# A change to a kernel

A Trainium2 kernel in Tile. Each change is traced through the code before it is run; then its result is given, and at the end why.

## The inputs

From the reference program:

~~~python
kernel_name = 'mk_macaron_d4_jaxref_r8_8adc66'
~~~

The reference program's inputs, by name, type and shape:

~~~text
L0_attn_x: float32 [4, 512, 128]
L0_attn_w_qkv: float32 [384, 128]
L0_attn_w_out: float32 [128, 128]
L0_attn_rel_emb: float32 [129, 8]
L0_ffn_input_patterns: float32 [1024, 128]
L0_ffn_process_input_weights: float32 [512, 1024]
L0_ffn_process_values: float32 [512, 64]
L0_ffn_output_input_weights: float32 [1024, 64]
L0_ffn_output_patterns: float32 [1024, 128]
L1_attn_Wq: float32 [128, 128]
L1_attn_Wk: float32 [128, 128]
L1_attn_Wv: float32 [128, 128]
L1_attn_Wo: float32 [128, 128]
L1_attn_Wb: float32 [128, 16]
L1_attn_bb: float32 [16]
L1_ffn_in_proj_w: float32 [384, 128]
L1_ffn_in_proj_b: float32 [384]
L1_ffn_out_proj_w: float32 [128, 128]
L1_ffn_out_proj_b: float32 [128]
L1_ffn_gate_w: float32 [8, 128]
L1_ffn_gate_b: float32 [8]
L1_ffn_expert_w: float32 [8, 128, 128]
L1_ffn_expert_b: float32 [8, 128]
L1_ffn_ln1_w: float32 [128]
L1_ffn_ln1_b: float32 [128]
L1_ffn_ln2_w: float32 [128]
L1_ffn_ln2_b: float32 [128]
L2_attn_Wqkv: float32 [384, 128]
L2_attn_Wout: float32 [128, 128]
L2_ffn_router_w: float32 [128, 8]
L2_ffn_router_b: float32 [8]
L2_ffn_w1: float32 [8, 128, 1024]
L2_ffn_b1: float32 [8, 1024]
L2_ffn_w2: float32 [8, 512, 128]
L2_ffn_b2: float32 [8, 128]
L3_attn_Wq: float32 [128, 128]
L3_attn_bq: float32 [128]
L3_attn_Wk: float32 [128, 128]
L3_attn_bk: float32 [128]
L3_attn_Wv: float32 [128, 128]
L3_attn_bv: float32 [128]
L3_attn_Wo: float32 [128, 128]
L3_attn_bo: float32 [128]
L3_ffn_wqkv: float32 [2, 128, 1536]
L3_ffn_q_scale: float32 [2, 64]
L3_ffn_k_scale: float32 [2, 64]
L3_ffn_wo: float32 [2, 512, 128]
L3_ffn_ln_g: float32 [2, 128]
L3_ffn_ln_b: float32 [2, 128]
L3_ffn_w1: float32 [2, 128, 682]
L3_ffn_b1: float32 [2, 682]
L3_ffn_w2: float32 [2, 341, 128]
L3_ffn_b2: float32 [2, 128]
~~~

## The kernel

This version passes the check below. Parts that the changes do not touch are left out, as marked.

~~~python
import math
from collections import deque
from contextlib import contextmanager
import numpy as np
import concourse.bass as bass
import concourse.tile as tile
from concourse import mybir
from concourse._compat import with_exitstack
from concourse.bass import ts
from concourse.masks import make_identity
F32, I32 = mybir.dt.float32, mybir.dt.int32
AF = mybir.ActivationFunctionType
ALU = mybir.AluOpType
AX = mybir.AxisListType
P = 128
B, S, D, H, HD = 4, 512, 128, 16, 8
NT = B * S // P
# ... lines 18 to 23 left out
HCH = [(0, 128), (128, 128), (256, HID - 256)]
KI, KP, KO = 128, 64, 128
SLOTS = NT + 7
class Columns:
    def __init__(self, blocks):
        self.at, self.n = {}, 0
        for name, width in blocks:
            self.at[name] = (self.n, self.n + width)
            self.n += width
    def __call__(self, t, name):
        a, b = self.at[name]
        return t[:, a:b]
    def pack(self, parts):
        out = np.zeros((P, self.n), np.float32)
        for name, (a, b) in self.at.items():
# ... lines 39 to 47 left out
W0 = Columns([
    ("ip", 1024), ("piw", 8 * 512), ("pv", 4 * 64), ("oiw", 1024), ("op", 8 * 128),
    ("wqkv", 384), ("wo", 128), ("E", 512),
# ... lines 51 to 78 left out
def tile_macaron(ctx, tc, x_in, const_in, vec_in, w0_in, ws_in, ws3_in, w2f_in, w3_in, out):
    nc = tc.nc
    pool = lambda name, **kw: tc.tile_pool(name=name, bufs=1, **kw)
    keep = ctx.enter_context(pool("keep"))
    dram = ctx.enter_context(pool("dram", space=bass.MemoryType.DRAM))
    psum = {}
    @contextmanager
    def banks(name, **bufs):
        with pool(name, space=bass.MemoryType.PSUM) as p:
# ... lines 88 to 96 left out
    w0 = keep.tile([P, WA], F32, tag="wa", name="w0")
    for a, b in ((W0.at["ip"][0], W0.at["ip"][1]), (W0.at["piw"][0], W0.at["op"][1]), (W0.at["wqkv"][0], W0.n)):
# ... lines 99 to 113 left out
    yT = keep.tile([P, B, S], F32, name="yT")
    yTf = yT.rearrange("p b s -> p (b s)")
    last_evac = [0]
    def evac(dst, src):
        last_evac[0] ^= 1
        if last_evac[0]:
            nc.scalar.copy(dst, src)
# ... lines 121 to 126 left out
    def mm_in_order(dst, lhsT, rhs, start=True, stop=True):
        tc.keep_in_program_order(nc.tensor.matmul(dst, lhsT=lhsT, rhs=rhs, start=start, stop=stop))
# ... lines 129 to 134 left out
    def inverse_root(sb, dst, src, name, op, c, eng=None):
# ... lines 136 to 141 left out
        for i in range(3):
            to = dst if i == 2 else yy
            eng.tensor_mul(t, yy, yy)
            if eng is nc.vector:
                eng.scalar_tensor_tensor(t, t, -0.5, xx, ALU.mult, ALU.mult)
                eng.scalar_tensor_tensor(to, t, 1.5, yy, ALU.add, ALU.mult)
            else:
                eng.tensor_mul(t, t, xx)
                eng.tensor_scalar(t, t, -0.5, 1.5, ALU.mult, ALU.add)
                eng.tensor_mul(to, t, yy)
# ... lines 152 to 165 left out
    def to_yT():
        for b in range(B):
# ... lines 168 to 170 left out
            evac(yT[:, b, :], pt)
    def statistics(src, b, eng=None):
# ... lines 173 to 180 left out
    def scaled(dst, src, b, stats):
        mv, r = stats
# ... lines 183 to 185 left out
    def normalize(dst, src, b, eng=None):
        scaled(dst, src, b, statistics(src, b, eng))
    def turn(b):
# ... lines 189 to 191 left out
        nc.scalar.copy(yT[:, b, :], pt)
# ... lines 193 to 202 left out
    def tick(busy=False):
        clock[0] += 1
        for c in list(chains):
# ... lines 206 to 208 left out
    def leave_normed(b, spare, gap, eng=None):
        st = []
        spare(1, lambda: st.append(statistics(x, b, eng)), False)
        def scale():
            scaled(y, x, b, st[0])
            ready.add(b)
        spare(gap, scale, False)
        spare(gap, lambda: turn(b))
    ready = set()
    def finish_chains(b=None):
        for c in list(chains):
# ... lines 220 to 239 left out
    def project_out(sb, o, rec, wo):
        ao = sb.tile([P, D], F32, tag="ao", name="ao", bufs=2)
        if rec is None:
            nc.vector.tensor_copy(ao, o)
        else:
            nc.vector.tensor_mul(
                ao.rearrange("p (h d) -> p h d", d=HD), o.rearrange("p (h d) -> p h d", d=HD), bcast(rec, HD)
            )
        pt = bank("t", "pt_o")
        transpose(pt[:, :D], ao)
        aoT = sb.tile([P, P], F32, tag="aoT", name="aoT", bufs=2)
        nc.scalar.copy(aoT, pt[:, :D])
        po = bank("m", "po")
        mm(po[:, :D], aoT, wo)
        return po[:, :D]
    def softmax_heads(sb, s, n):
# ... lines 256 to 259 left out
        nc.scalar.activation(s, s, AF.Exp, scale=SC8)
# ... lines 261 to 282 left out
    def l0_ffn(tag):
        with pool(tag) as sb:
            begin(sb)
            acc = sb.tile([P, 8, B], F32, name="acc")
            ip = W0(w0, "ip")
            for c in range(8):
                for b in range(B):
                    pa = bank("s", "pa")
                    mm(pa, ip[:, ts(c, P)], yT[:, b, :])
                    ga = sb.tile([P, S], F32, tag="ga", name="ga", bufs=2)
                    nc.scalar.activation(ga, pa, AF.Gelu, accum_out=acc[:, c, b : b + 1])
            def top(vals, n, k, name):
                w = sb.tile([B, n], F32, tag=f"w{n}", name=f"w_{name}")
                first = None
                for i in range(k // 8):
                    m8 = sb.tile([B, 8], F32, tag=f"m8{min(i, 1)}", name="m8", bufs=2)
                    nc.vector.max(m8, vals if i == 0 else w)
                    nc.vector.match_replace(w, m8, vals if i == 0 else w, GONE)
                    first = m8 if first is None else first
                return w, first
            def masked(w, vals, n, name, **kw):
                r = sb.tile([B, n], F32, tag=f"r{n}", name=name)
                nc.vector.scalar_tensor_tensor(r, w, GONE, vals, ALU.is_equal, ALU.mult, **kw)
                return r
            def columns(row, n, name):
                pt = bank("t", "pt_c")
                for c in range(n):
                    transpose(pt[:, ts(c, B)], row[:, ts(c, P)])
                r = sb.tile([P, n, B], F32, tag="cols", name=name, bufs=2)
                nc.vector.tensor_copy(r, pt[:, : n * B].rearrange("p (n b) -> p n b", b=B))
                return r
            ra = sb.tile([B, 1024], F32, tag="ra", name="ra")
            for half in range(2):
                pt = bank("t", "pt_a")
                for c in range(4):
                    transpose(pt[:B, ts(c, P)], acc[:, half * 4 + c, :])
                nc.vector.tensor_scalar_mul(ra[:, ts(half, 512)], pt[:B, :], 1.0 / S)
            w, _ = top(ra, 1024, KI, "in")
            reprT = columns(masked(w, ra, 1024, "repr"), 8, "reprT")
            pp = bank("m", "pp")
            piw = W0(w0, "piw").rearrange("p (c n) -> p c n", n=512)
            for c in range(8):
                mm(pp[:B, :], reprT[:, c, :], piw[:, c, :], c == 0, c == 7)
            pa = sb.tile([B, 512], F32, name="pact")
            nc.scalar.activation(pa, pp[:B, :], AF.Gelu)
            w, first = top(pa, 512, KP, "proc")
            nm = sb.tile([B, 1], F32, name="nm")
            nc.vector.tensor_scalar_mul(nm, first[:, 0:1], -1.0)
            ea = sb.tile([B, 512], F32, name="ea")
            nc.scalar.activation(ea, pa, AF.Exp, bias=nm)
            sm = sb.tile([B, 1], F32, name="sm")
            pw = masked(w, ea, 512, "pw", accum_out=sm)
            nc.vector.reciprocal(sm, sm)
            nc.vector.tensor_scalar_mul(pw, pw, sm)
            pwT = columns(pw, 4, "pwT")
            pg = bank("m", "pg")
            pv = W0(w0, "pv").rearrange("p (c n) -> p c n", n=64)
            for c in range(4):
                mm(pg[:64, :B], pv[:, c, :], pwT[:, c, :], c == 0, c == 3)
            agg = sb.tile([64, B], F32, name="agg")
            nc.vector.tensor_copy(agg, pg[:64, :B])
            oa = sb.tile([B, 1024], F32, tag="ra", name="oa")
            oiw = W0(w0, "oiw")
            for half in range(2):
                po = bank("m", "po0")
                mm(po[:B, :], agg, oiw[:64, ts(half, 512)])
                nc.scalar.activation(oa[:, ts(half, 512)], po[:B, :], AF.Gelu)
            w, _ = top(oa, 1024, KO, "out")
            oT = columns(masked(w, oa, 1024, "osel"), 8, "oT")
            po = bank("m", "po1")
            op = W0(w0, "op").rearrange("p (c n) -> p c n", n=D)
            for c in range(8):
                mm(po[:B, :D], oT[:, c, :], op[:, c, :], c == 0, c == 7)
            o4 = sb.tile([B, D], F32, name="o4")
            nc.vector.tensor_copy(o4, po[:B, :D])
            pb = bank("m", "pb")
            selb = const("selb")
            for b in range(B):
                mm(pb[:, ts(b, D)], selb[:B, ts(b, P)], o4)
            for b in range(B):
                xb = x[:, ts(b, TB), :]
                nc.vector.scalar_tensor_tensor(xb, rows(pb[:, ts(b, D)], TB), 0.5, xb, ALU.mult, ALU.add)
    def l0_attn():
        pin = tc.keep_in_program_order
# ... lines 367 to 373 stand in the diff
                v2s.append(sb.tile([P, 16, 8, 2 * VW], F32, name=f"v2{i}"))
                nc.gpsimd.memset(v2s[i], 0.0)
                nc.gpsimd.memset(v2s[i][0:64, :, :, HD : HD + 1], 1.0)
                nc.gpsimd.memset(v2s[i][64:128, :, :, VW + HD : 2 * VW], 1.0)
                kms.append(sb.tile([P, 4, 32 + S], F32, name=f"km{i}"))
                nc.gpsimd.memset(kms[i][:, :, 0:32], 0.0)
            skews = []
# ... lines 381 to 387 stand in the diff
                if stats[b]:
                    scaled(y, x, b, stats[b])
# ... lines 390 to 395 stand in the diff
                qT[b] = sb.tile([P, S], F32, tag="qT", name="qT", bufs=2)
                pin(nc.scalar.copy(qT[b], pq))
            def relative(n):
# ... lines 399 to 417 stand in the diff
                    nc.sync.dma_start(rel[n // 2][32 * c : 32 * c + 32, n % 2, :], src)
            def keys(b):
                pk = bank("m", "pk")
                mm_in_order(pk, wqkv[:, 128:256], yT[:, b, :])
                for j in range(4):
                    to, mj = kms[b % 2][:, j, 32:], kmask[:, j : j + 1]
                    if j % 2:
                        pin(nc.scalar.activation(to, pk, AF.Copy, scale=mj))
                    else:
                        pin(nc.vector.tensor_scalar_mul(to, pk, mj))
# ... lines 428 to 438 stand in the diff
                    for h in range(2):
                        pin(nc.scalar.copy(to[64 * h : 64 * h + 64, :, VW * h : VW * h + HD], src[64 * h : 64 * h + 64, :, h, :]))
                else:
                    a = const("pm2")
                    mask = bass.AP(a.tensor, a.offset, [list(a.ap[0]), [0, 32], [HD, 2], [1, HD]])
                    pin(nc.vector.tensor_mul(to.rearrange("p n (g c) -> p n g c", c=VW)[:, :, :, :HD], src, mask))
            def scores(n):
                if n % 2:
                    return
                b = n // TB
                pg = [bank("s", "pg0") for _ in range(4)]
                for t2 in range(2):
                    for c in range(4):
                        for g in range(4):
                            k = 32 * ((n % TB + t2) * 4 + c)
                            mm_in_order(
                                pg[g][32 * c : 32 * c + 32, ts(t2, 256)].rearrange("p (j k) -> p j k", k=64),
                                qT[b][32 * g : 32 * g + 32, k : k + 32], kms[b % 2][32 * g : 32 * g + 32, :, k : k + 64],
                            )
                s = sb.tile([P, 2, H, 64], F32, tag="s", name="s", bufs=3)
                for g in range(4):
                    pin(nc.vector.tensor_add(
                        s[:, :, ts(g, 4), :].rearrange("p t h k -> p t (h k)"),
                        pg[g].rearrange("p (t n) -> p t n", t=2), rel[n // 2][:, :, ts(g, 256)],
                    ))
                for i in range(2):
                    mx = sb.tile([P, H], F32, tag="mx", name="mx", bufs=3)
                    si = s[:, i, :, :]
                    pin(nc.vector.tensor_reduce(mx, si, AX.X, ALU.max))
                    nc.gpsimd.tensor_sub(si, si, bcast(mx, 64))
                    steps[n + i] = si
            def exponentials(n):
                pin(nc.scalar.activation(steps[n], steps[n], AF.Exp, scale=SC8))
            def turn_weights(n):
                s = steps[n].rearrange("p (a h) k -> p a (h k)", h=2)
                PT = sb.tile([P, 8, P], F32, tag="PT", name="PT", bufs=2)
                for half in range(2):
                    pt = bank("t", "pt0")
                    for i in range(4):
                        transpose_in_order(pt[:, ts(i, P)], s[:, 4 * half + i, :])
                    pin(nc.scalar.copy(PT[:, ts(half, 4), :].rearrange("p a b -> p (a b)"), pt))
                steps[n] = PT
            def with_values(n):
                b, t = n // TB, n % TB
                PT = steps.pop(n)
                po = bank("m", "po_l0")
                for hp in range(8):
                    for c in range(4):
                        mm_in_order(
                            po[32 * c : 32 * c + 32, ts(hp, 2 * VW)], PT[:, hp, ts(c, 32)], v2s[b % 2][:, t * 4 + c, hp, :]
                        )
                o = po[:, : H * VW].rearrange("p (h c) -> p h c", c=VW)
                rec = sb.tile([P, H], F32, tag="rec", name="rec", bufs=2)
                pin(nc.vector.reciprocal(rec, o[:, :, HD]))
                if t == 0:
                    ao[b] = sb.tile([P, TB, D], F32, tag="ao", name="ao", bufs=2)
                pin(nc.vector.tensor_mul(ao[b][:, t, :].rearrange("p (h d) -> p h d", d=HD), o[:, :, :HD], bcast(rec, HD)))
            def turn_sums(b):
                pt = bank("m", "pt_o")
                for t in range(TB):
                    transpose_in_order(pt[:, ts(t, P)], ao[b][:, t, :])
                aoT[b] = sb.tile([P, S], F32, tag="aoT", name="aoT", bufs=2)
                pin(nc.scalar.copy(aoT[b], pt))
            def output(b):
                po = bank("m", "po")
                for t in range(TB):
                    mm_in_order(po[:, ts(t, D)], aoT[b][:, ts(t, P)], wo)
                xb = x[:, ts(b, TB), :].rearrange("p t d -> p (t d)")
# ... lines 507 to 513 stand in the diff
            stages = (
                (scores, 0), (exponentials, 1), (relative, -4), (turn_weights, 2), (None, 0), (with_values, 3),
                (relative_by_key, -3),
            )
            for n in range(-9, NT + 4):
                for place, (part, lag) in enumerate(stages):
                    if part and 0 <= n - lag < NT:
                        part(n - lag)
                    for f, at, when in parts:
                        b, rest = divmod(n - at, TB)
                        if place == when and not rest and 0 <= b < B:
                            f(b)
                    if n >= 0 or place == 0:
                        tick()
    def masked_keys(sb, src):
        km = sb.tile([P, 4, S], F32, tag="km", name="km", bufs=2)
        for j in range(4):
            mj = kmask[:, j : j + 1]
            if j % 2:
                nc.scalar.activation(km[:, j, :], src, AF.Identity, scale=mj)
            else:
                nc.vector.tensor_scalar_mul(km[:, j, :], src, mj)
        return km
    LEAD = 5
    VW = HD + 1
    MIX = dict(k=1, q=2, o=1, m=1)
    def marked_keys(sb, src, bias):
        km = sb.tile([P, 4, S], F32, tag="km", name="km", bufs=2)
        for j in range(4):
            mj, bj = kmask[:, j : j + 1], bias[:, j : j + 1]
            if j % 2:
                nc.scalar.activation(km[:, j, :], src, AF.Identity, scale=mj, bias=bj)
            else:
                nc.vector.tensor_scalar(km[:, j, :], src, mj, bj, ALU.mult, ALU.add)
        return km
    def attention_tiles(sb):
        vh, nm = [], []
        for i in range(2):
            v = sb.tile([P, TB, H * VW + 32 - VW], F32, tag=f"vh{i}", name=f"vh{i}")
            nc.gpsimd.memset(v, 1.0)
            vh.append(v)
            n = sb.tile([P, TB, P], F32, tag=f"nm{i}", name=f"nm{i}")
            nc.gpsimd.memset(n, 0.0)
            nm.append(n)
        return vh, nm
    def values(vh, b, wv, bias):
        pv = bank("m", "pv")
        for t in range(TB):
            mm_in_order(pv[:, ts(t, D)], yT[:, b, ts(t, P)], wv)
        b3 = bass.AP(bias.tensor, bias.offset, [list(bias.ap[0]), [0, TB], [HD, H], [1, HD]])
        nc.vector.tensor_add(
            vh[:, :, : H * VW].rearrange("p t (h c) -> p t h c", c=VW)[:, :, :, :HD],
            pv.rearrange("p (t h d) -> p t h d", h=H, d=HD), b3,
        )
    def dense_attention(sb, prepare, finish, wo, masked):
        vhs, nms = attention_tiles(sb)
        seqs, units = {}, [(b, j) for b in range(B) for j in range(4)]
        n_steps = TB * len(units)
        qxs, PTs, pos, later = {}, {}, {}, {}
        order = [0, 3, 2, 1]
        def seq(b):
            if b not in seqs:
                seqs[b] = {"vh": vhs[b % 2], "ao": sb.tile([P, TB, D], F32, tag="ao", name="ao", bufs=2)}
            return seqs[b]
        def maxima(step, half):
            (b, j), qt = units[step // TB], order[step % TB]
            qT, km = seqs[b]["q"], seqs[b]["k"]
            nk = (qt + 1) * P if masked else S
            pq = bank("q", "pq_at")
            for i in range(2):
                g = half * 2 + i
                mm_in_order(
                    pq[:, i * 512 : i * 512 + nk],
                    qT[32 * g : 32 * g + 32, ts(qt, P)], km[32 * g : 32 * g + 32, j, :nk],
                )
            nm = nms[j % 2]
            if not masked:
                a = nm[:, qt, 0:1]
                to = bass.AP(a.tensor, a.offset + 64 * half + HD * (j ^ 1), [list(a.ap[0]), [32, 2]])
                nc.vector.tensor_reduce(to, pq.rearrange("p (i n) -> p i n", i=2), AX.X, ALU.max)
                return
            for i in range(2):
                at = 64 * half + 32 * i + HD * (j ^ 1)
                s = sb.tile([P, S], F32, tag="s", name="s")
                nc.vector.tensor_tensor_reduce(
                    s[:, :nk], pq[:, i * 512 : i * 512 + nk], causal[:, S - nk :], 1.0, -BIG, ALU.add, ALU.max,
                    nm[:, qt, at : at + 1],
                )
        def queries(u):
# ... lines 603 to 620 left out
        def weights(step, half, pk):
            q0 = step % TB * P if masked else 0
            PT = sb.tile([P, 2, S], F32, tag="PT", name="PT", bufs=4)
            nc.scalar.activation(PT[:, :, q0:], pk[:, :, q0:], AF.Exp, scale=SC8)
# ... lines 625 to 630 left out
        def with_values(step, half):
# ... lines 632 to 636 left out
            PT = PTs.pop((step, half))
            for i in range(2):
                g = half * 2 + i
                at = (4 * g + j) * VW
                mm_in_order(
                    pos[u][32 * g : 32 * g + 32, q0:], seqs[b]["vh"][:, kt, at : at + 32], PT[:, i, q0:],
                    kt == 0, kt == TB - 1,
                )
        def end(u):
            b, j = units[u]
            ao, oT = seqs[b]["ao"], oTs.pop(u)
# ... lines 648 to 653 left out
            nc.vector.tensor_mul(
                ao.rearrange("p t (g c) -> p (t g) c", c=32)[:, :, HD * j : HD * j + HD], o3[:, :, 0:HD], bcast(rec, HD)
            )
        def output(b):
            pt = bank("m", "pt_ao")
            for t in range(TB):
                transpose_in_order(pt[:, ts(t, P)], seqs[b]["ao"][:, t, :])
            aoT = sb.tile([P, S], F32, tag="oT", name="aoT")
            nc.scalar.copy(aoT, pt)
            seqs[b]["aoT"] = aoT
        def project(b):
            po = bank("m", "po_ao")
            for t in range(TB):
                mm_in_order(po[:, ts(t, D)], seqs[b]["aoT"][:, ts(t, P)], wo)
# ... lines 668 to 670 left out
        for u, (b, j) in enumerate(units):
            n = TB * u
            later.setdefault((n - 1, 0), []).append(lambda u=u: queries(u))
# ... lines 674 to 677 left out
            if j == 0:
                for at, f in prepare(b, seq(b)["vh"], seq(b)):
                    if b or at >= -LEAD:
                        later.setdefault((n + math.floor(at), int(at % 1 * 2)), []).append(f)
                    else:
                        f()
        for n in range(-LEAD, n_steps + 5):
            for half in range(2):
# ... lines 686 to 690 left out
                if 1 <= n <= n_steps:
                    with_values(n - 1, half)
                    if half and n % TB == 0:
                        u = n // TB - 1
                        oTs[u] = sb.tile([P, S], F32, tag="oT", name="oT")
                        nc.scalar.copy(oTs[u], pos.pop(u))
# ... lines 697 to 701 left out
    def l1_ffn(tag, xb):
        with pool(tag) as sb, banks(tag + "ps", **MIX):
# ... lines 704 to 706 left out
            def prepare(b, vh, seq):
                def norm():
                    seq["ready"] = take(b)
                    if not seq["ready"]:
                        seq["stats"] = statistics(x, b, nc.gpsimd if b else nc.vector)
                def scale():
                    if not seq["ready"]:
                        scaled(y, x, b, seq.pop("stats"))
                def features():
                    if not seq["ready"]:
                        turn(b)
                def rotate():
                    pw = bank("m", "pw")
                    mm_in_order(pw, const("perm"), yT[:, b, :])
# ... lines 721 to 723 left out
                    nc.gpsimd.tensor_mul(t2, yT[:, b, :], CT)
                    nc.vector.tensor_add(seq["in"], seq["in"], t2)
                def queries():
                    pq = bank("m", "pq1")
                    mm_in_order(pq, WS(ws, "1f_wq"), seq["in"])
                    seq["q"] = sb.tile([P, S], F32, tag="qT", name="qT", bufs=2)
                    nc.scalar.activation(seq["q"], pq, AF.Identity, bias=bq)
                def keys():
# ... lines 732 to 734 left out
                    nc.scalar.copy(kT, pk)
                    seq["k"] = marked_keys(sb, kT, bkm)
                return (
                    (-19, norm), (-17.5, scale), (-16, features), (-13.5, rotate), (-11.5, queries), (-9.5, keys),
# ... lines 739 to 746 left out
    def l1_experts(sb, b):
# ... lines 748 to 757 left out
        def gates():
            pl = bank("m", "pl")
            for t in range(TB):
                mm_in_order(pl[:, ts(t, 8)], yT[:, b, ts(t, P)], WS(ws, "gate"))
# ... lines 762 to 778 left out
        def turn_gates():
# ... lines 780 to 783 left out
            nc.scalar.copy(st["gT"], pt[:8, :])
# ... lines 785 to 789 left out
        def experts(t):
            pe = bank("q" if "q" in psum["bufs"] else "d", "pe1")
            for half in range(2):
                mm_in_order(pe[:, ts(half, 512)], yT[:, b, ts(t, P)], ew[:, ts(half, 512)])
# ... lines 794 to 812 left out
    def l1_attn():
        with pool("l1a") as sb, banks("l1aps", d=2, m=3, o=1):
# ... lines 815 to 819 left out
            seqs, steps = {}, {}
            def project(n):
# ... lines 822 to 830 left out
                mm_in_order(pq[:, :400], yT[:, b, ts(t, P)], w)
                nc.scalar.activation(sq[:, t, :], pq[:, 0:256], AF.Square)
                nc.scalar.copy(qkv[:, t, :], pq[:, :400])
                if t == TB - 1:
                    scale(b)
            def scale(b):
# ... lines 837 to 846 left out
                for t in range(TB):
                    a = vm[:, t, 0, 0:1]
                    to = bass.AP(a.tensor, a.offset, [list(a.ap[0]), [32, 4], [D + HD, 4], [1, HD]])
                    nc.vector.tensor_mul(
                        to, qkv[:, t, 256:384].rearrange("p (g j d) -> p g j d", g=4, j=4),
                        beta[:, t, :].rearrange("p (g j) -> p g j", g=4)[:, :, :, None].to_broadcast([P, 4, 4, HD]),
                    )
            def to_features(n):
# ... lines 855 to 860 left out
                nc.scalar.copy(qkT.rearrange("p a b -> p (a b)"), pt[:, 0:256])
                qm = sb.tile([P, 4, P], F32, tag="qm", name="qm", bufs=2)
                nc.vector.tensor_tensor(qm, rows(qkT[:, 0, :], 4), bcast(kmask, P), ALU.mult)
                steps[n] = {"qkT": qkT, "qm": qm}
            def scores(n):
                qkT, qm = steps[n]["qkT"], steps[n].pop("qm")
                PT = sb.tile([P, H, P], F32, tag="PT", name="PT", bufs=2)
                for half in range(2):
# ... lines 869 to 875 left out
                    to = PT[:, ts(half, 8), :]
                    if half:
                        nc.scalar.copy(to.rearrange("p h l -> p (h l)"), pss)
                        nc.gpsimd.affine_select(
                            to, to, pattern=[[0, 8], [1, P]], base=0, channel_multiplier=-1, compare_op=ALU.is_ge, fill=0.0
                        )
                    else:
                        nc.vector.tensor_mul(to, pss.rearrange("p (h l) -> p h l", l=P), rows(const("m1"), 8))
                steps[n]["PT"] = PT
            def with_values(n):
                b, t = n // TB, n % TB
                vm, st = vms[b % 2], steps[n]
# ... lines 888 to 896 left out
                if t < TB - 1:
                    pst = bank("o", "pst")
                    a = vm[:, t, 0, 0:1]
                    v = bass.AP(a.tensor, a.offset, [list(a.ap[0]), [32, 4], [D + HD, 4], [1, HD]])
# ... lines 901 to 907 left out
                nc.scalar.copy(oT, po[:, :P])
                steps[n] = {"oT": oT}
            def output(n):
                b, t = n // TB, n % TB
                pz = bank("m", "pz_1a")
                mm_in_order(pz[:, :D], steps.pop(n)["oT"], wo)
# ... lines 914 to 924 left out
    def l2_ffn(tag):
        with pool(tag) as sb, banks(tag + "ps", d=2, t=2, m=2):
# ... lines 927 to 944 left out
            before = sb.tile([P, NT, 8], F32, name="before")
# ... lines 946 to 966 left out
            to = sb.tile([P, NT, 8], F32, name="to")
            nc.vector.scalar_tensor_tensor(to, rows(base, NT), float(P), pos[:, 0:128].rearrange("p (t e) -> p t e", e=8), ALU.mult, ALU.add)
            nc.vector.tensor_mul(to, to, oh)
            di, qi = sb.tile([P, NT], I32, name="di"), sb.tile([P, NT], I32, name="qi")
            df, slot, place = (sb.tile([P, NT], F32, name=n) for n in ("df", "slot", "place"))
            nc.vector.tensor_reduce(df, to, AX.X, ALU.add)
# ... lines 973 to 991 left out
            def load(s):
                e = nc.values_load(ei[0:1, s : s + 1], engines=[mybir.EngineType.SP], min_val=0, max_val=7)
                w[s] = sb.tile([P, W2F.n], F32, tag="w", name="w", bufs=5)
                nc.sync.dma_start(w[s], w2f_in[bass.ds(e, 1), :, :].rearrange("e p n -> (e p) n"))
            def fetch(s):
                xg = sb.tile([P, D], F32, tag="xg", name="xg", bufs=4)
                nc.gpsimd.indirect_dma_start(xg, None, yd[:, :], bass.IndirectOffsetOnAxis(ap=come[:, s : s + 1], axis=0))
                xT[s] = xg
            def to_features(s):
# ... lines 1001 to 1003 left out
                nc.scalar.copy(xT[s], pt[:, :P])
# ... lines 1005 to 1024 left out
            def send(s):
                nc.gpsimd.indirect_dma_start(od[:, :], bass.IndirectOffsetOnAxis(ap=go[:, s : s + 1], axis=0), out_rows.pop(s), None)
# ... lines 1027 to 1033 left out
    def l2_attn():
        with pool("l2a") as sb:
            begin(sb)
            for b in range(B):
                qk = []
                for n in "qk":
                    p1, p2 = bank("s", "p1"), bank("s", "p2")
                    mm(p1, WS(ws, f"2a_{n}"), yT[:, b, :])
                    mm(p2, WS(ws, f"2a_{n}s"), yT[:, b, :])
# ... lines 1043 to 1048 left out
                qT = qk[0]
                km = masked_keys(sb, qk[1])
                v4 = sb.tile([P, 16, D], F32, tag="v4", name="v4")
                for n4 in range(4):
                    pv = bank("t", "pv2")
                    for i in range(4):
                        n = n4 * 4 + i
                        for r in range(4):
                            mm(pv[32 * r : 32 * r + 32, ts(i, D)], yT[:, b, ts(n, 32)], WS(ws, "2a_v"))
                    nc.vector.tensor_mul(
                        v4[:, ts(n4, 4), :], pv.rearrange("p (n d) -> p n d", d=D), rows(const("pm4"), 4)
                    )
                s = sb.tile([P, TB, 512], F32, tag="s", name="s")
                for g in range(4):
                    pss = bank("s", "ps_2a")
                    for t in range(TB):
                        for c in range(4):
                            n = t * 4 + c
                            mm(
                                pss[32 * c : 32 * c + 32, ts(t, P)].rearrange("p (j k) -> p j k", k=32),
                                qT[32 * g : 32 * g + 32, ts(n, 32)],
# ... lines 1070 to 1078 left out
                for t in range(TB):
# ... lines 1080 to 1082 left out
                    PT = sb.tile([P, 4, P], F32, tag="PT", name="PT", bufs=2)
# ... lines 1084 to 1091 left out
    def l3_attn():
        with pool("l3a") as sb:
            with banks("l3apa", **MIX):
                def prepare(b, vh, seq):
                    def first(n):
                        p1 = bank("m", "p1")
                        mm_in_order(p1, WS3(ws3, f"3a_{n}"), yT[:, b, :])
                        seq[n] = sb.tile([P, S], F32, tag=f"t{n}", name="t1", bufs=2)
                        nc.vector.scalar_tensor_tensor(seq[n], p1, WS3(ws3, f"3a_b{n}"), CT, ALU.add, ALU.mult)
                    def second(n):
                        p2 = bank("m", "p2")
                        mm_in_order(p2, WS3(ws3, f"3a_{n}s"), yT[:, b, :])
# ... lines 1104 to 1119 left out
    def l3_ffn(w3, tag, first):
        with pool(tag) as sb, banks(tag + "ps", d=3, m=2):
# ... lines 1122 to 1131 left out
            def act_copy(dst, src):
                tc.keep_in_program_order(nc.scalar.copy(dst, src))
# ... lines 1134 to 1144 left out
            def open_unit(u):
# ... lines 1146 to 1149 left out
                shift(hT, yT[:, b, :])
# ... lines 1151 to 1153 left out
            def project(step):
# ... lines 1155 to 1160 left out
                pv = bank("m", "pv3")
                mm_in_order(pv, h, W(l, "wv"))
# ... lines 1163 to 1180 left out
                act_copy(v, pv)
# ... lines 1182 to 1188 left out
            def to_features(step):
# ... lines 1190 to 1197 left out
                qT = sb.tile([P, 4, P], F32, tag="qT", name="qT", bufs=3)
                act_copy(qT.rearrange("p c n -> p (c n)"), pt[:, 0:512])
# ... lines 1200 to 1203 left out
                s_state[step]["qT"] = qT
            def weights(step):
                u, t = step // TB, step % TB
                qT, kT = s_state[step].pop("qT"), u_state[u]["kT"]
                ps = pair("ps3")
                for fc in range(4):
                    for w in range(2):
                        for r in range(2):
                            at = r * 512 + fc * P
                            k0 = t * P + w * 64
                            mm_in_order(
                                ps[64 * w : 64 * w + 64, at : at + P],
                                qT[64 * r : 64 * r + 64, fc, ts(w, 64)], kT[64 * r : 64 * r + 64, fc, k0 : k0 + P],
# ... lines 1217 to 1231 left out
            def turn_weights(step):
# ... lines 1233 to 1236 left out
                PT = sb.tile([P, 8, P], F32, tag="PT", name="PT", bufs=2)
                act_copy(PT.rearrange("p h n -> p (h n)"), pt)
                s_state[step]["PT"] = PT
            def with_values(step):
                u, t = step // TB, step % TB
                st = s_state[step]
                PT = st["PT"]
# ... lines 1244 to 1256 left out
            def attended(u):
# ... lines 1258 to 1262 left out
                z = yT[:, b, :]
# ... lines 1264 to 1275 left out
            def variance(u):
                sq = u_state[u].pop("sq")
                pv = bank("m", "pvar")
                for t in range(TB):
                    mm_in_order(pv[:, 2 * t : 2 * t + 2], sq[:, ts(t, P)], onesm[:, 0:2])
                rs = sb.tile([P, TB], F32, tag="rs", name="rs", bufs=2)
                nc.vector.tensor_copy(rs, pv[:, : 2 * TB].rearrange("p (t i) -> p t i", i=2)[:, :, 0])
# ... lines 1283 to 1295 left out
            def hidden(u, c):
                l, b = units[u]
                at, n = HCH[c]
# ... lines 1299 to 1302 left out
                mm_in_order(p[:n, 0:512], w1[:, HID + at : HID + at + n], h2)
                mm_in_order(p[:n, 512:1024], w1[:, at : at + n], h2)
# ... lines 1305 to 1309 left out
            def close_unit(u):
# ... lines 1311 to 1313 left out
                z = yT[:, b, :]
# ... lines 1315 to 1319 left out
            def leave(b):
                pt = bank("m", "pt_z")
                for t in range(TB):
                    transpose_in_order(pt[:, ts(t, P)], yT[:, b, ts(t, P)])
# ... lines 1324 to 1361 left out
        w3 = keep.tile([P, WA], F32, tag="wa", name="w3")
# ... lines 1363 to 1407 left out
def _rotary_tables():
# ... lines 1409 to 1416 left out
    scale = base[None, :] ** power[:, None]
    scale = np.concatenate([scale, scale], -1)
    sign = np.where(np.arange(64) < 32, -1.0, 1.0)[None, :]
    c, s = np.cos(freqs), np.sin(freqs) * sign
    tabs = np.stack([8 * c * scale, c / scale, 8 * s * scale, s / scale], 1).astype(f)
# ... lines 1422 to 1424 left out
def _layouts(d):
# ... lines 1426 to 1431 left out
    w0 = W0.pack({
        "ip": d["L0_ffn_input_patterns"].T, "piw": _chunks(d["L0_ffn_process_input_weights"].T),
        "pv": _chunks(d["L0_ffn_process_values"]), "oiw": d["L0_ffn_output_input_weights"].T,
        "op": _chunks(d["L0_ffn_output_patterns"]), "wqkv": qkv0.T, "wo": d["L0_attn_w_out"].T,
# ... lines 1436 to 1503 left out
~~~

## The check

Each version is built for the chip and then run in the instruction-level simulator with its race detector on. The run must end, and the outputs must be finite and agree with the reference within bounds. A version can fail by a data race, a semaphore race, a deadlock, NaN or inf, wrong values, a read of memory that it has not written, or a refusal by the build. The simulator fills memory that was never written with NaN and refuses most reads of bytes that still belong to an earlier tile. Tile gives a tile its slot at its first write; tiles of one tag take their slots in the order in which the code first writes them, while other ready work may be reordered; a deadlock over slots is found when the kernel is built.

## Change 1, to the kernel above

~~~diff
--- before.py
+++ after.py
@@ -367,7 +367,7 @@
         with pool("l0a") as sb:
             wqkv, wo, E = W0(w0, "wqkv"), W0(w0, "wo"), W0(w0, "E")
             qes, v2s, kms = [], [], []
-            for i in range(3):
+            for i in range(2):
                 qes.append(sb.tile([P, H, 64], F32, name=f"qe{i}"))
                 nc.gpsimd.memset(qes[i], NEG)
             for i in range(2):
@@ -381,7 +381,7 @@
             for b in range(B):
                 skews.append(dram.tile([1, 32 + S * 1024], F32, tag=f"skew{b}", name=f"skew{b}"))
                 nc.sync.dma_start(skews[b][:, 0:32], qes[0][0:1, 0, 32:64])
-            stats, qT, steps, rel, ao, aoT = {}, {}, {}, {}, {}, {}
+            stats, twice, qT, steps, rel, ao, aoT = {}, {}, {}, {}, {}, {}, {}
             def stat(b):
                 stats[b] = None if take(b) else statistics(x, b, None if b else nc.vector)
             def scale(b):
@@ -390,6 +390,16 @@
             def features(b):
                 if stats[b]:
                     turn(b)
+            def repeated(b):
+                twice[b] = sb.tile([P, 16, P], F32, tag="twice", name="twice")
+                a = yT[:, b, 0:1]
+                for n, to in (([[0, 4], [1, 32]], twice[b][:, 0, :]), ([[32, 15], [0, 2], [1, 64]], twice[b][:, 1:, :])):
+                    src = bass.AP(a.tensor, a.offset, [list(a.ap[0])] + n)
+                    if len(n) == 2:
+                        to = to.rearrange("p (r k) -> p r k", k=32)
+                    else:
+                        to = to.rearrange("p n (r k) -> p n r k", k=64)
+                    pin(nc.scalar.copy(to, src))
             def queries(b):
                 pq = bank("m", "pq")
                 mm_in_order(pq, wqkv[:, 0:128], yT[:, b, :])
@@ -399,19 +409,19 @@
                 b, t = n // TB, n % TB
                 pe = bank("m", "pe")
                 mm_in_order(pe, qT[b][:, ts(t, P)], E)
-                qe, pe3 = qes[n % 3][:, :, 0:32], pe.rearrange("p (h o) -> p h o", o=32)
+                qe, pe3 = qes[n % 2][:, :, 0:32], pe.rearrange("p (h o) -> p h o", o=32)
                 if t == 0:
                     pin(nc.vector.tensor_add(qe, pe3, rows(const("m0o"), H)))
                 else:
                     pin(nc.scalar.copy(qe, pe3))
                 at = 32 + t * P * 1024
                 nc.sync.dma_start(
-                    skews[b][0, at : at + P * 1024].rearrange("(p n) -> p n", p=P), qes[n % 3].rearrange("p h o -> p (h o)")
+                    skews[b][0, at : at + P * 1024].rearrange("(p n) -> p n", p=P), qes[n % 2].rearrange("p h o -> p (h o)")
                 )
             def relative_by_key(n):
                 b, t = n // TB, n % TB
                 if n % 2 == 0:
-                    rel[n // 2] = sb.tile([P, 2, 1024], F32, tag="rel", name="rel", bufs=3)
+                    rel[n // 2] = sb.tile([P, 2, 1024], F32, tag="rel", name="rel", bufs=2)
                 flat = skews[b][0, 0:1]
                 for c in range(4):
                     src = bass.AP(flat.tensor, flat.offset + 31 + (t * P + 32 * c) * 1024, [[1023, 32], [1, 1024]])
@@ -428,11 +438,7 @@
             def values(b, n4):
                 pv = bank("m", "pv")
                 for i in range(4):
-                    n = n4 * 4 + i
-                    m = 64 if n else 32
-                    for a in range(0, P, m):
-                        k = max(32 * n - 32, 0)
-                        mm_in_order(pv[a : a + m, ts(i, D)], yT[:, b, k : k + m], wqkv[:, 256:384])
+                    mm_in_order(pv[:, ts(i, D)], twice[b][:, n4 * 4 + i, :], wqkv[:, 256:384])
                 to = v2s[b % 2][:, ts(n4, 4), :, :].rearrange("p n g c -> p (n g) c")
                 src = pv.rearrange("p (n g d) -> p n g d", g=2, d=HD)
                 if n4 % 2:
@@ -507,7 +513,7 @@
                 pin(nc.vector.tensor_add(xb, po, xb))
                 leave_normed(b, chain(b), 4)
             parts = [
-                (stat, -9, 4), (scale, -8, 4), (features, -7, 4), (queries, -6, 4), (keys, -4, 4),
+                (stat, -9, 4), (scale, -8, 4), (features, -7, 4), (queries, -6, 4), (repeated, -5, 4), (keys, -4, 4),
                 (lambda b: values(b, 0), -3, 4), (lambda b: values(b, 1), -2, 4), (lambda b: values(b, 2), -1, 4),
                 (lambda b: values(b, 3), 0, 4), (turn_sums, 7, 4), (output, 7, 6),
             ]
~~~

### Trace

1. The diff, hunk by hunk.
- `for i in range(2)`: `qes` shrinks from three tiles of [P,16,64] F32 to two.
- A dict `twice` joins the others.
- New `repeated(b)`: a tile [P,16,P] F32, tag `twice`, no `bufs`, written by two pinned ScalarE copies from `yT[:, b]`.
- `relative`: `n % 3` becomes `n % 2` in the write and in the DMA source.
- `relative_by_key`: tag `rel` goes from `bufs=3` to `bufs=2`.
- `values`: the column-tiled matmuls become one 128-column matmul per `i`, with lhsT `twice[b][:, n4 * 4 + i, :]`.
- `parts`: `(repeated, -5, 4)` is inserted between `queries` and `keys`.

2. `qes` with two tiles. `relative(n)` writes columns 0:32 of `qes[n % 2]`, then the DMA reads the whole tile. Could write n land on DMA n-2 while it still reads? These are long-lived tiles, so Tile records the write-after-read and makes the copy wait. The NEG columns 32:64 are set once by `nc.gpsimd.memset(qes[i], NEG)` for both tiles, and only `[:, :, 0:32]` is rewritten. `qes[0][0:1, 0, 32:64]` still exists for the skew heads. No `qes[2]` remains. The wait points to a program-earlier DMA, so it costs time only.

3. `rel` with two slots. `relative_by_key` has lag -3 at place 6, so loop n runs `relative_by_key(n+3)`.
- Loop -3 opens rel[0], loop -2 fills its second half, and loop -1 opens rel[1].
- Loop 0, place 0: `scores(0)` reads rel[0].
- Loop 1, place 6: rel[2] wants rel[0]'s slot; its last reader was in loop 0.
- Middle trip: loop 7 opens rel[5] in rel[3]'s slot, which `scores(6)` read in loop 6.
- Last: rel[7] opens in loop 11, and rel[5] was read in loop 10.

Every reader comes earlier in program order than the reuse.

4. Addresses in `repeated`. The first source is [[0,4],[1,32]] into `twice[b][:, 0, :]` seen as (4,32): block 0 holds tokens 0..31 four times. The removed code had k = 0, m = 32 for n = 0, at four offsets. The second is [[32,15],[0,2],[1,64]] into blocks 1..15: block n starts at 32(n-1) = 32n-32, twice 64. The last element is 14*32+63 = 511, inside S = 512. All 16 blocks are written, so no NaN arises. The pattern is partition plus three dims, with the partition only in dim 0.

5. The matmul in `values`: lhsT [128,128], rhs [128,128], output `pv[:, ts(i, D)]` on all partitions. Each has start True and no accumulation follows. As the Trainium skill's PSUM page puts it, `first_mm` clears bits and not data, so earlier column blocks keep their values. The numbers equal the removed ones.

6. Is `yT[:, b]` ready for `repeated(b)`? `features` is at 4b-7 and `repeated` at 4b-5, so the write precedes the read, and Tile orders them.

7. Space: `qes` gives back 16*64*4 = 4096 bytes per partition and `rel` 2*1024*4 = 8192. `twice` takes 16*128*4 = 8192. The total shrinks.

8. How long does one `twice` tile live? The pool is made with `bufs=1` and the tile passes none, so tag `twice` has one slot. In the loop, `f` runs when n - at = 4b, i.e. n = 4b + at:
- `repeated(b)` in loop 4b-5, place 4;
- `values(b,0..3)` in loops 4b-3, 4b-2, 4b-1, 4b, place 4;
- `repeated(b+1)` in loop 4b-1, place 4, ahead of `values(b,2)` in `parts` order.

So the first write of `twice[b+1]` stands in the program before `values(b,2)` and `values(b,3)`, which still read `twice[b]`. It must wait for instructions written later than itself. Does that close into a cycle?

9. What is held behind that wait? `pin(nc.scalar.copy(to, src))` keeps the copy in program order on ScalarE, so the pinned ScalarE instructions that follow it, with no unpinned one between, stand behind it. TensorE runs its `mm_in_order` and `transpose_in_order` work in program order as well. The question is whether TensorE can reach `values(b,3)` without a ScalarE result that comes after `repeated(b+1)`.

10. b = 0: `repeated(1)` in loop -1. TensorE then needs `values(0,2)`, `scores(0)`, `relative(4)`, `keys(1)` and `values(0,3)`. `qT[1]` comes from `queries(1)` in loop -2, before the stall. `relative(4)` has t = 0, so its bank is emptied by VectorE. `keys(1)` holds an `m` bank until its ScalarE halves run, so `values(0,3)` needs a second `m` bank. The bank counts are in left-out lines, so this trip is undecided.

11. b = 1: `repeated(2)` in loop 3, `values(1,3)` in loop 4. `turn_weights(2)` in loop 4 transposes steps exponentiated in loop 3, place 1, before the stall. It also depends on the unseen bank counts. No turn_sums lies between, since `turn_sums(0)` is at 7.

12. b = 2: `repeated(3)` in loop 4*3-5 = 7, place 4. The list then gives, in loop 7:
- place 4: `values(2,2)`, then `turn_sums(0)` (at 7, place 4), whose `pin(nc.scalar.copy(aoT[b], pt))` is on ScalarE behind `repeated(3)`;
- place 6: `output(0)`, whose `mm_in_order(po[:, ts(t, D)], aoT[b][:, ts(t, P)], wo)` reads that `aoT[0]`.

Then in loop 8, place 4, comes `values(2,3)`, pinned on TensorE behind `output(0)`.

The chain: `repeated(3)` waits for the slot of `twice[2]`; the slot is released after the `values(2,3)` matmuls; those stand behind `output(0)` on TensorE; `output(0)` needs the `aoT[0]` copy; that copy stands behind `repeated(3)` on ScalarE. The chain returns to its start, and no bank count enters into it.

13. Could the copy be moved past, or the slot freed early? A release depends on all accessors of the tile, and `values(2,3)` reads blocks 12..15 of `twice[2]`. Both sides are pinned, so the scheduler has no freedom to put `output(0)` after `values(2,3)` or the `aoT` copy before `repeated(3)`. The cycle holds on every schedule.

14. Weighing. The `qes` and `rel` reductions, the addresses and the matmul shapes hold. The one-slot `twice` tag, reopened in loop 4b-1 while its last reader is in loop 4b, produces a cycle between ScalarE and TensorE no later than b = 2, possibly earlier if `m` or `t` banks are few. Slots are assigned at build, so the forecast is a deadlock found there, before any value is computed.

Verdict before the run: it deadlocks (chance of passing: 4 in 100).

### Result

The version deadlocked.

~~~text
DeadlockException: Deadlock detected!
Tile w3_2719 (needed by I-2720, InstDMACopy from kernel.py::1369) is waiting for a slot of tag 'wa' of pool 'keep' (bufs=1); all of that tag's slots are held by w0_64.
Tile twice_1312 (needed by I-1313, InstTensorCopy from kernel.py::402) is waiting for a slot of tag 'twice' (without tag= or offset=, a tile's tag is its name) of pool 'l0a' (bufs=1); all of that tag's slots are held by twice_934.
If the tiles on a line above must be live at the same time, raise bufs= for their tag or give some of them another tag.
  line 1505, in kernel: with tile.TileContext(nc) as tc:
~~~

## Trying a fix

Step 8 found it: `twice_1312` wants the one slot (`bufs=1`) that `twice_934` holds until later `values` calls. `w3_2719`, waiting on `w0_64`, is likely a consequence. Moving `repeated` behind the previous `values(b, 3)` frees the slot first and, unlike `bufs=2`, costs no 8192 bytes.

~~~diff
--- before.py
+++ after.py
@@ -514,5 +514,5 @@
                 leave_normed(b, chain(b), 4)
             parts = [
-                (stat, -9, 4), (scale, -8, 4), (features, -7, 4), (queries, -6, 4), (repeated, -5, 4), (keys, -4, 4),
+                (stat, -9, 4), (scale, -8, 4), (features, -7, 4), (queries, -6, 4), (repeated, -4, 6), (keys, -4, 4),
                 (lambda b: values(b, 0), -3, 4), (lambda b: values(b, 1), -2, 4), (lambda b: values(b, 2), -1, 4),
                 (lambda b: values(b, 3), 0, 4), (turn_sums, 7, 4), (output, 7, 6),
~~~

Now `repeated(b)` runs in loop 4b-4, place 6; `values(b-1, 3)` ran in that loop at place 4, and `values(b, 0)` follows in loop 4b-3. Every reader of the old tile stands earlier, so the slot wait points backwards. Space is unchanged. The remaining risk is a second fault that the deadlock hid, in the two-tile `qes`, the two-slot `rel` or the hand-built patterns; their printed orders and addresses look sound. Chance of passing: 90 in 100.

The patched version passed the check.

The run confirms that moving `repeated` to `(-4, 6)` clears the slot cycle; the patched version was not run on a chip. It cures the fault; of the change, only the place of `repeated` in `parts` is different. It gives up part of the lead of `repeated(b)` over `values(b, 0)`, from two loops to less than one. Passing `bufs=2` for `twice` could keep that lead, but was not run, and its fit in SBUF is unknown.

## Why change 1 failed

Deciding rule, from the code and from Tile's release, which depends on all accessors: when all slots of a tag are held, the next tile of that tag cannot get its first write until the tile whose slot it takes has had its last access. If that access needs work queued behind the write, the build deadlocks.

Before the change no such slot existed: `values` read `yT[:, b, k : k + m]` directly, so no staging copy on ScalarE waited for a later `values` to free a slot.

On a chip. The build stops while the instructions are being ordered, so no program exists and nothing reaches a chip.

The trace in hindsight. The trace reached the real cause: step 8 decided it by setting the write of `twice[b+1]` against its last reader, and step 12 closed the cycle without unseen bank counts. Steps 10 and 11 stayed open because those counts are left out. The patched version keeps two `qes` tiles, `rel` with `bufs=2` and the same addresses and matmuls, so its pass agrees with steps 2 to 7, though no run tested those hunks alone.

To carry over. When a staged pipeline gains a tile, compare the loop and place of the first write that reuses its slot with those of its last reader. If the write comes first, follow the pinned engine queues, and the slots that they wait for, to see whether that reader needs anything queued behind the write.
